# A change to a kernel

A Trainium2 kernel in raw Bass. Each change is traced through the code before it is run; then its result is given, and at the end why.

## The inputs

From the reference program:

~~~python
kernel_name = 'mk_rec_standalone_d1_rec_r8_67ad18'
~~~

The reference program's inputs, by name, type and shape:

~~~text
r_coords: float32 [2048, 10, 2]
r_region_idx: int32 [2048, 10]
r_poi_idx: int32 [2048, 10]
r_car_idx: int32 [2048]
r_week_idx: int32 [2048]
r_time_idx: int32 [2048]
L0_rec_region_tbl: float32 [1250, 8]
L0_rec_poi_tbl: float32 [64, 4]
L0_rec_car_tbl: float32 [62500, 16]
L0_rec_week_tbl: float32 [7, 3]
L0_rec_time_tbl: float32 [1440, 8]
L0_rec_W_rp: float32 [12, 32]
L0_rec_b_rp: float32 [32]
L0_rec_W_co: float32 [2, 8]
L0_rec_b_co: float32 [8]
L0_rec_conv_w: float32 [3, 40, 32]
L0_rec_conv_b: float32 [32]
L0_rec_Wih0: float32 [1024, 59]
L0_rec_Whh0: float32 [1024, 256]
L0_rec_bih0: float32 [1024]
L0_rec_bhh0: float32 [1024]
L0_rec_Wih1: float32 [1024, 256]
L0_rec_Whh1: float32 [1024, 256]
L0_rec_bih1: float32 [1024]
L0_rec_bhh1: float32 [1024]
L0_rec_W1: float32 [256, 512]
L0_rec_b1: float32 [512]
L0_rec_W2: float32 [512, 1024]
L0_rec_b2: float32 [1024]
L0_rec_W3: float32 [1024, 512]
L0_rec_b3: float32 [512]
~~~

## The kernel

This version passes the check below. Parts that the changes do not touch are left out, as marked.

~~~python
from contextlib import ExitStack
import concourse.bass as bass
from concourse import mybir
F32 = mybir.dt.float32
F32R = mybir.dt.float32r
F16 = mybir.dt.float16
BF16 = mybir.dt.bfloat16
I32 = mybir.dt.int32
ALU = mybir.AluOpType
ACT = mybir.ActivationFunctionType
AX = mybir.AxisListType
P = 128
NCOL = 512
# ... lines 14 to 16 left out
DMA = 16
# ... lines 18 to 23 left out
PAIR_WIN = 4
SIDES = 2
POI_PIECES = 5
# ... lines 27 to 29 left out
BIAS_AT = 64
class Cell:
    def __init__(self, layer, t, counts, bank0, before, slots=None, first=False, last=False, batch=None,
                 x_part=None):
        self.layer, self.t, self.first, self.last = layer, t, first, last
# ... lines 35 to 37 left out
        self.opening = False
        self.follows_opening = False
# ... lines 40 to 42 left out
        self.bank0 = bank0
        self.before = before
        self.read_slot, self.write_slot = slots if slots else ((t + 1) % 2, t % 2)
        self.gates = [g for g in GATE_ORDER if not (first and g == GATE_F)]
# ... lines 47 to 64 left out
    return Cell(layer, t, base.counts(layer, t), bank0, before, first=(t == 0), last=(layer == 1 and t == last_t),
                batch=base.batch, x_part=x_part)
def opening_cells(steps):
    base = Base(0, steps, plain)
    first = make_cell(base, 0, 0, 0, None, steps - 1)
    first.opening = True
    second = make_cell(base, 0, 1, 6 % 4, (0, base.tile(1)), steps - 1)
    second.x_part = None
    second.follows_opening = True
    return (first, second) + early_cells(base, steps - 1)
def early_cells(base, last_t):
    bank = 14 % 4
# ... lines 77 to 79 left out
def stages(eng, nbatch, steps):
# ... lines 81 to 83 left out
    def cell(base, layer, t, bank0, before):
        return "cell", make_cell(base, layer, t, bank0, before, last_t)
    def body(n, following):
        reg = plain if isinstance(n, int) else snap
        base = Base(n, steps, reg)
        bank = (14 + 6) % 4
        yield cell(base, 0, 3, bank, (1, base.tile(2)))
        yield cell(base, 1, 2, bank, (0, base.tile(4)))
# ... lines 92 to 96 left out
            yield "cell", Cell(0, t, (tile + 8, half + 2, rec + 2, half + 2), bank, (1, tile), slots=(odd, even),
                               batch=n, x_part=2)
            yield "cell", Cell(1, None, (tile, half, rec, rec + 2), bank, (0, tile + 16), slots=(even, odd))
        yield cell(base, 0, last_t - 1, bank, (1, base.tile(last_t - 2)))
# ... lines 101 to 103 left out
        yield cell(base, 1, last_t - 2, bank, (0, base.tile(last_t)))
        yield cell(base, 0, last_t, bank, (1, base.tile(last_t - 1)))
# ... lines 106 to 111 left out
        before = (0, base.tiles + tiles)
        if following:
            yield "emb_gates", n + 1, 1
            after = Base(n + 1, steps, reg)
            opening = cell(after, 0, 0, bank, (1, base.tile(last_t)))
# ... lines 117 to 139 left out
def build(nc, d):
    B, T, _ = d["r_coords"].shape
    REG, D_REG = d["region_tbl"].shape
    POI, D_POI = d["poi_tbl"].shape
    CAR, D_CAR = d["car_tbl"].shape
    WEEK, D_WEEK = d["week_tbl"].shape
# ... lines 146 to 148 left out
    TAPS, D_NV, D_CONV = d["conv_w"].shape
    D_FEAT = D_REG + D_POI + 2
    D_EMB = D_CAR + D_WEEK + D_TIME
    D_X = D_CONV + D_EMB
    GATES, H = d["Whh0"].shape
    HK = H // P
    M = GATES // P
    D1, D2, D3 = d["W1"].shape[1], d["W2"].shape[1], d["W3"].shape[1]
    K1, K2, O = D1 // P, D2 // P, D3 // P
    STEPS = T - TAPS + 1
    NB = B // NCOL
    GR = NCOL // P
    TT = P // D_CONV
    CH = STEPS // TT
    WIN = (TT + TAPS - 1)
    KF = WIN * D_FEAT
    KP = PAIR_WIN * D_FEAT
    Q = 32
    HALF = NCOL // 2
# ... lines 168 to 173 left out
    with ExitStack() as ctx:
        def sb(name, shape, dt, stack=ctx):
            return stack.enter_context(nc.sbuf_tensor(name, shape, dt))
        def sem(name):
            return ctx.enter_context(nc.semaphore(name))
# ... lines 179 to 182 left out
        week_rows = sb("week_rows", [P, NB * GR, D_WEEK], F32)
# ... lines 184 to 195 left out
        emb_in = sb("emb_in", [P, NCOL], F32R)
        wx_rep = sb("wx_rep", [P, M, 7, Q], F32)
        wx = sb("wx", [3 * Q, GATES], F32R)
        we = sb("we", [P, GATES], F32R)
# ... lines 200 to 217 left out
        with ExitStack() as early:
            PAD = (WIN - TAPS) * D_FEAT
# ... lines 220 to 229 left out
            poi_tbl = sb("poi_tbl", [P, D_POI], F32, early)
            poi_rest = sb("poi_rest", [P, 2, D_POI], F32, early)
            poi_part = sb("poi_part", [P, 3, D_POI], BF16, early)
            poi_block = sb("poi_block", [P, SIDES, 3, D_POI], BF16, early)
# ... lines 234 to 239 left out
            week_tbl = sb("week_tbl", [P, WEEK, D_WEEK], F32, early)
            week_number = sb("week_number", [P, WEEK], F32, early)
            week_hot = sb("week_hot", [P, NB * GR, WEEK], F32, early)
            week_part = sb("week_part", [P, NB * GR, D_WEEK, WEEK], F32, early)
        x_in = sb("x_in", [3 * Q, STEPS, NCOL], F32R)
        emb_gates = sb("emb_gates", [P, M, NCOL], F32)
        gates, cell_c, tanh_c, h_part = [], [], [], []
# ... lines 247 to 268 left out
        acc = ctx.enter_context(nc.psum_tensor("acc", [P, 4, NCOL], F32))
        aux = ctx.enter_context(nc.psum_tensor("aux", [P, 4, NCOL], F32))
        first_idx_in, small_idx_in, later_idx_in = sem("first_idx_in"), sem("small_idx_in"), sem("later_idx_in")
        coords_in, later_coords_in = sem("coords_in"), sem("later_coords_in")
        poi_flat_in, poi_tbl_in = sem("poi_flat_in"), sem("poi_tbl_in")
# ... lines 274 to 277 left out
        week_tbl_in, b1_in = sem("week_tbl_in"), sem("b1_in")
        w1_in, w2_in, w3_in, b3_in = (sem("w1_in"), [sem(f"w2_in{i}") for i in range(W2_PARTS)], sem("w3_in"),
                                       sem("b3_in"))
        rows_first_in = [sem("rows_even_in"), sem("rows_odd_in")]
        rows_in = [sem("rows0_in"), sem("rows1_in")]
        emb_rows_in = sem("emb_rows_in")
        zeroed, proj_zeroed, proj_t_zeroed, block_zeroed = (sem("zeroed"), sem("proj_zeroed"), sem("proj_t_zeroed"),
                                                           sem("block_zeroed"))
        small_zeroed, small_step, small_ready = sem("small_zeroed"), sem("small_step"), sem("small_ready")
        small_turned, small_put = sem("small_turned"), sem("small_put")
# ... lines 288 to 290 left out
        week_step, week_put, week_copied = sem("week_step"), sem("week_put"), sem("week_copied")
# ... lines 292 to 294 left out
        poi_part_step, poi_part_put, poi_block_put = sem("poi_part_step"), sem("poi_part_put"), sem("poi_block_put")
# ... lines 296 to 308 left out
        w12_acc, w12_put = sem("w12_acc"), sem("w12_put")
# ... lines 310 to 316 left out
        emb_turned, emb_act, emb_step, emb_ready = sem("emb_turned"), sem("emb_act"), sem("emb_step"), sem("emb_ready")
# ... lines 318 to 322 left out
        x_put = [sem("x0_put"), sem("x1_put"), sem("x2_put")]
# ... lines 324 to 326 left out
        gate_acc, gate_act = both("gate_acc"), both("gate_act")
# ... lines 328 to 333 left out
        OPENING_TILES = 6
# ... lines 335 to 342 left out
        WX_BANKS = (0, 1, 3, 2)
        SPREAD_BANKS = (0, 1, 3, 2, 0)
        ACC, AUX = ([bank[:, b, :] for b in range(4)] for bank in (acc, aux))
        WH_BANKS = ((AUX[0], AUX[1], ACC[3], AUX[0]), (AUX[2], AUX[0], AUX[3], ACC[3]),
# ... lines 347 to 356 left out
        def x_count(part, n):
            return ((n * 3 + HALVES_DMAS) * DMA, (n * 3 * (TT - 1) + PAIR * HALVES_DMAS) * DMA,
                    (n + 1) * (3 * TT * DMA))[part]
# ... lines 360 to 386 left out
        def _(sp):
# ... lines 388 to 402 left out
            sp.wait_ge(proj_zeroed, 2)
# ... lines 404 to 414 left out
            load(conv_w[TAPS * D_NV:TAPS * D_NV + 1, :, :], d["conv_b"].rearrange("(a s o) -> a s o", a=1, s=1)
                 .to_broadcast([1, TT, D_CONV]), conv_w_in)
            load(week_tbl[:, :, :].rearrange("p w d -> p (w d)"),
                 d["week_tbl"].rearrange("(a w) d -> a (w d)", a=1).partition_broadcast(P)[:, 0, :], week_tbl_in)
# ... lines 419 to 424 left out
                    row = (layer * 2 + i) * M
                    load(bias_nat[row:row + M, :], d[f"{k}{layer}"].rearrange("(m p) -> m p", p=P), bias_loaded)
            load(bias_nat[4 * M:BIASES, :], d["b2"].rearrange("(k p) -> k p", p=P), bias_loaded)
            load(w3[:, :, :], d["W3"].rearrange("(k p) n -> p k n", p=P), w3_in)
            load(b3_row[:, :], d["b3"].rearrange("(a n) -> a n", a=1).partition_broadcast(P)[:, 0, :], b3_in)
# ... lines 430 to 435 stand in the diff
                sp.wait_ge(conv_hi_put, chunk_of(n, c) + 1)
                sp.wait_ge(conv_lo_put, chunk_of(n, c) + 1)
                for k in range(TT):
                    t = c * TT + k
                    put_x(sp, t, slice(k * D_CONV, (k + 1) * D_CONV), slice(c * NCOL, (c + 1) * NCOL),
                          slice(0, NCOL), x_put[0 if t == 0 else c + 1])
            put_chunk(0, 1)
            out_rows = d["out"].rearrange("(n g p) o -> p n g o", p=P, g=GR)
            for stage in stages(sp, NB, STEPS):
# ... lines 445 to 447 left out
                elif kind == "head":
                    n = stage[1]
                    for g in range(GR):
                        sp.wait_ge(y_put, n * GR + g + 1)
                        sp.dma_start(out_rows[:, n, g, :], y[:, g, :]).then_inc(y_out, DMA)
                    sp.wait_ge(y_out, (n + 1) * GR * DMA)
                    sp.sem_inc(y_free, 1)
            sp.wait_ge(y_out, NB * GR * DMA)
        @block.gpsimd
        def _(pool):
# ... lines 458 to 462 left out
            for side in range(SIDES):
                if side:
                    pool.wait_ge(number_ready, side)
                nc.gpsimd.iota(poi_number[side * POI:(side + 1) * POI, :], pattern=[[0, 1]], base=0,
                               channel_multiplier=1, allow_small_or_imprecise_dtypes=True).then_inc(number_ready, 1)
            pool.wait_ge(number_ready, SIDES)
            nc.gpsimd.memset(poi_spread_f[:, :, :], 0.0).then_inc(poi_spread_step, 1)
            for side in range(SIDES):
                half = poi_spread_f[:, :, side * POI:(side + 1) * POI]
                pool.wait_ge(poi_spread_step, side + 1)
                nc.gpsimd.affine_select(out=half, in_=half, compare_op=ALU.not_equal, fill=1.0,
                                        base=-side * POI_PIECES, pattern=[[-1, POI_PIECES], [0, POI]],
                                        channel_multiplier=1).then_inc(poi_spread_step, 1)
            pool.wait_ge(poi_spread_step, 1 + SIDES)
            nc.gpsimd.tensor_copy(poi_spread[:, :, :], poi_spread_f[:, :, :]).then_inc(poi_spread_ready, 1)
            nc.gpsimd.iota(week_number[:, :], pattern=[[1, WEEK]], base=0, channel_multiplier=0,
                           allow_small_or_imprecise_dtypes=True).then_inc(week_number_ready, 1)
            nc.gpsimd.memset(proj_t[:, :], 0.0).then_inc(proj_t_zeroed, 1)
            nc.gpsimd.memset(poi_block[:, :, :, :], 0.0).then_inc(block_zeroed, 1)
            nc.gpsimd.memset(wx_rep[:, :, 3:7, D_EMB:Q], 0.0).then_inc(wx_copied, 1)
            nc.gpsimd.memset(emb[:, :, 0, D_EMB:Q], 0.0).then_inc(zeroed, 1)
            pool.wait_ge(zeroed, 1)
            def pace(n, cells):
                base = Base(n - 1, STEPS, plain)
                for layer, t in cells:
                    begin, tiles = (base.tile(t), 8) if t < STEPS else (Base(n, STEPS, plain).tile(t - STEPS),
# ... lines 489 to 494 stand in the diff
                    if tiles is not None:
                        at = next(tiles, None)
                        if at is not None:
                            pool.wait_ge(gate_acc[at[0]], at[1])
                def gather(k, out, rows, landed):
                    wait_tile()
                    pool.indirect_dma_start(out, None, tables[k], bass.IndirectOffsetOnAxis(ap=rows, axis=0)
                                            ).then_inc(landed, DMA)
                def gather_steps(begin, end, poi, landed):
                    for t in range(begin, end):
                        for g in range(GR):
                            gather("region", feat[:, g, t, 0:D_REG], idx["region"][:, n * GR + g, t:t + 1], landed)
                            if poi:
                                gather("poi", feat[:, g, t, D_REG:D_REG + D_POI],
                                       idx["poi"][:, n * GR + g, t:t + 1], landed)
# ... lines 510 to 512 left out
                                          ).then_inc(coords_put, 1)
                def gather_emb(begin, end):
                    for g in range(begin, end):
                        for k, at, cols in (("car", CAR_AT, slice(0, D_CAR)),
                                            ("time", TIME_AT, slice(D_CAR + D_WEEK, D_EMB))):
# ... lines 518 to 525 stand in the diff
                    pool.wait_ge(emb_rows_in, (n + 1) * (2 * GR * DMA))
                    nc.gpsimd.tensor_copy(emb[:, :, 1:4, :],
                                          emb[:, :, 0, :].unsqueeze(2).to_broadcast([P, GR, 3, Q])
# ... lines 529 to 542 stand in the diff
                        landed = rows_in[0 if t < WIN else 1]
                        gather_steps(t, t + 1, False, landed)
                        pool.wait_ge(landed, (t - (PAIR_WIN if t < WIN else WIN) + 1) * GR * DMA)
                else:
                    for c in range(CH):
# ... lines 548 to 555 left out
                    rows = GR * (2 + 2 * WIN)
                    tiles = (begun[i * len(begun) // rows] for i in range(rows))
# ... lines 558 to 564 left out
        def _(act):
# ... lines 566 to 606 left out
            def put_wx_hi():
                for b in range(4):
                    act.wait_ge(wx_acc, b + 1)
                    out, rows = (wx, 3 * Q) if b < 2 else (we, 4 * Q)
# ... lines 611 to 737 left out
        def _(dve):
# ... lines 739 to 744 left out
            for at, rows in ((CAR_AT, CAR), (TIME_AT, TIME), (DAY_AT, WEEK)):
                nc.vector.memset(small_rows[at:at + Q, 0:1], float(rows)).then_inc(small_step, 1)
                nc.vector.memset(small_rows[at:at + Q, 1:2], float(rows - 1)).then_inc(small_step, 1)
            dve.sem_inc(gate_sum, OPENING_TILES)
            dve.sem_inc(y_free, 1)
            def indices(i, k, rows, groups, loaded):
                dve.wait_ge(*loaded)
                raw, wrap = idx_raw[k][:, groups, :], idx_wrap[:, groups, :]
                nc.vector.tensor_scalar(wrap, raw, 0.0, float(rows), ALU.is_lt, ALU.mult).then_inc(idx_step, 1)
                dve.wait_ge(idx_step, 2 * i + 1)
                nc.vector.tensor_tensor(wrap, wrap, raw, ALU.add).then_inc(idx_step, 1)
                dve.wait_ge(idx_step, 2 * i + 2)
                nc.vector.tensor_scalar(idx[k][:, groups, :], wrap, 0.0, float(rows - 1), ALU.max, ALU.min
                                        ).then_inc(idx_ready, 1)
            def small_indices():
                dve.wait_ge(small_idx_in, 3 * DMA)
                dve.wait_ge(small_step, 6)
                nc.vector.tensor_scalar(small_wrap[:, :], small_raw[:, :], 0.0, small_rows[:, 0:1], ALU.is_lt, ALU.mult
                                        ).then_inc(small_step, 1)
                dve.wait_ge(small_step, 7)
                nc.vector.tensor_tensor(small_wrap[:, :], small_wrap[:, :], small_raw[:, :], ALU.add
                                        ).then_inc(small_step, 1)
                dve.wait_ge(small_step, 8)
                nc.vector.tensor_scalar(small_wrap[:, :], small_wrap[:, :], 0.0, small_rows[:, 1:2], ALU.max, ALU.min
                                        ).then_inc(small_ready, 1)
# ... lines 770 to 791 stand in the diff
                                        apply_absolute_value=True).then_inc(row_max_done, 1)
            def row_scales(layer):
                steps = 0
                dve.wait_ge(row_max_done, (1, 3)[layer])
                if layer == 1:
# ... lines 797 to 806 left out
                nc.vector.tensor_scalar(row_scale[:, layer, :].bitcast(I32), bits, -1.0, float(SCALE_FROM),
                                        ALU.mult, ALU.add).then_inc(prep, 1)
                nc.vector.tensor_scalar(unscale[:, layer, :].bitcast(I32), bits, float(-UNSCALE_BY), None,
                                        ALU.add).then_inc(prep, 1)
# ... lines 811 to 816 left out
            def put_wh_lo(i, begin=0, end=len(QUARTERS)):
                for a in range(begin, end):
# ... lines 819 to 821 left out
                    nc.vector.tensor_tensor(wh[:, i, LO, k, cols], WH_BANKS[i][a], wh[:, i, HI, k, cols],
                                            ALU.subtract).then_inc(wh_lo_put, 1)
            def put_wx_lo():
                for b in range(4):
                    out, rows = (wx, 3 * Q) if b < 2 else (we, 4 * Q)
                    cols = slice(b % 2 * NCOL, (b % 2 + 1) * NCOL)
                    dve.wait_ge(wx_hi_put, b + 1)
                    nc.vector.tensor_tensor(out[2 * Q:rows, cols], aux[2 * Q:rows, WX_BANKS[b], :],
                                            out[2 * Q:rows, cols].bitcast(F32), ALU.subtract).then_inc(wx_lo_put, 1)
# ... lines 831 to 839 left out
            def add_biases():
# ... lines 841 to 843 left out
                nc.vector.tensor_copy(b2_col[:, :], acc[:, 2, 4 * M:BIASES]).then_inc(b2_put, 1)
# ... lines 845 to 847 left out
            def add_head_bias():
                dve.wait_ge(w12_put, K2)
                dve.wait_ge(b2_put, 1)
                nc.vector.tensor_tensor(b12[:, :], w12_t[:, :, H], b2_col[:, :], ALU.add).then_inc(b12_ready, 1)
            def sum_head_bias():
# ... lines 853 to 856 left out
                for k in range(1, K2):
                    dve.wait_ge(head_sum_step, k)
                    nc.vector.scalar_tensor_tensor(head_sum[:, :], w3[:, k, :], b12[:, k:k + 1], head_sum[:, :],
                                                   ALU.mult, ALU.add).then_inc(head_sum_step, 1)
            def put_head_lo(a):
                dve.wait_ge(head_hi_put, a + 1)
                nc.vector.tensor_tensor(w_head[:, LO, a, :], head_bank, w_head[:, HI, a, :].bitcast(F32),
                                        ALU.subtract).then_inc(head_low_put, 1)
            def put_w1():
                dve.wait_ge(w1_turned, 2)
                nc.vector.tensor_copy(w1_t[:, 2:4, 0:H], acc[:, 1, :].rearrange("p (k a) -> p k a", k=2)
                                      ).then_inc(w1_put, 1)
            def poi_indices():
                dve.wait_ge(poi_flat_in, DMA)
                nc.vector.tensor_scalar(poi_wrap[:, :], poi_flat[:, :], 0.0, float(POI), ALU.is_lt, ALU.mult
                                        ).then_inc(poi_step, 1)
                dve.wait_ge(poi_step, 1)
                nc.vector.tensor_tensor(poi_wrap[:, :], poi_wrap[:, :], poi_flat[:, :], ALU.add).then_inc(poi_step, 1)
                dve.wait_ge(poi_step, 2)
                nc.vector.tensor_scalar(poi_row[:, :], poi_wrap[:, :], 0.0, float(POI - 1), ALU.max, ALU.min
                                        ).then_inc(poi_row_put, 1)
            def poi_one_hot(begin, end):
                dve.wait_ge(number_ready, SIDES)
                columns = poi_hot[:, :, :].rearrange("p b t -> p (b t)")
                for i in range(begin, end):
# ... lines 882 to 903 stand in the diff
                nc.vector.tensor_copy(poi_sum[:, :, :, :], rows[:, :, :, 2, :]).then_inc(poi_sum_step, 1)
                dve.wait_ge(poi_sum_step, 1)
                nc.vector.tensor_tensor(poi_sum[:, :, :, :], poi_sum[:, :, :, :], rows[:, :, :, 1, :], ALU.add
                                        ).then_inc(poi_sum_step, 1)
                dve.wait_ge(poi_sum_step, 2)
                groups = GR // SIDES
                for side in range(SIDES):
                    nc.vector.tensor_tensor(feat[:, side * groups:(side + 1) * groups, :, D_REG:D_REG + D_POI],
                                            poi_sum[:, :, side, :].rearrange("p (g t) f -> p g t f", g=groups),
                                            rows[:, :, side, 0, :].rearrange("p (g t) f -> p g t f", g=groups),
                                            ALU.add).then_inc(poi_put, 1)
            def elu(chunk, cols, out, free):
                dve.wait_ge(tanh_done, chunk + 1)
                nc.vector.tensor_scalar(neg_part[:, cols], tanh_part[:, cols], -1.0, 1.0, ALU.mult, ALU.add
# ... lines 918 to 921 left out
                nc.vector.scalar_tensor_tensor(neg_part[:, cols], tanh_part[:, cols], 2.0, neg_part[:, cols],
                                               ALU.mult, ALU.mult).then_inc(elu_step, 1)
# ... lines 924 to 928 left out
                for part, count in free:
                    dve.wait_ge(x_put[part], count)
# ... lines 931 to 933 left out
                nc.vector.tensor_tensor(conv_lo[:, c, to], relu_part[:, cols], conv_hi[:, c, to].bitcast(F32),
                                        ALU.subtract).then_inc(conv_lo_put, 1)
            def split_emb(n):
                dve.wait_ge(emb_act, n + 1)
                dve.wait_ge(emb_step, n + 1)
                for q in (1, 3):
                    rows = slice(q * Q, (q + 1) * Q)
                    nc.vector.tensor_tensor(emb_in[rows, :], emb_tanh[rows, :], emb_in[rows, :].bitcast(F32),
                                            ALU.subtract).then_inc(emb_ready, 1)
# ... lines 943 to 999 left out
            def cell(s):
                layer = s.layer
                if s.first and layer == 0:
                    sums(s, 0)
                    if s.left is not None:
                        update_h(s.left, 1, 1)
                    update_c(s, layer, 0)
                    sums(s, 1)
                    update_c(s, layer, 1)
                    update_h(s, layer, 0)
                    update_h(s, layer, 1)
                elif layer == 0:
                    update_c(s, layer, 0)
                    update_c(s, layer, 1)
                    update_h(s, layer, 0)
                    update_h(s, layer, 1)
                else:
                    update_c(s, layer, 0)
                    update_h(s, layer, 0)
                    update_c(s, layer, 1)
                    if not s.leaves:
                        update_h(s, layer, 1)
            def add_y(n, begin, end):
                if begin == 0:
                    dve.wait_ge(y_free, n + 1)
                for g in range(begin, end):
                    dve.wait_ge(y_acc, n * GR + g + 1)
                    nc.vector.tensor_tensor(y[:, g, :], aux[:, g, :], b_head[:, :], ALU.add).then_inc(y_put, 1)
            def final_cell(s):
                for p, (j, cols) in enumerate(FINAL_PARTS):
# ... lines 1030 to 1033 left out
                    dve.wait_ge(gate_act[1], acts + 2)
                    nc.vector.tensor_tensor(ig[:, j, cols], i_gate, g_gate, ALU.mult).then_inc(ig_done[1], 1)
                    if p == 2:
                        add_y(NB - 1, 0, GR // 2)
                    dve.wait_ge(gate_act[1], acts + 3)
                    nc.vector.tensor_tensor(c, f_gate, c, ALU.mult).then_inc(fc_done[1], 1)
                    dve.wait_ge(ig_done[1], s.rec + (p + 1))
                    dve.wait_ge(fc_done[1], s.rec + (p + 1))
                    nc.vector.tensor_tensor(c, c, ig[:, j, cols], ALU.add).then_inc(c_done[1], 1)
                    dve.wait_ge(gate_act[1], acts + 4)
                    dve.wait_ge(tanh_c_done[1], s.half + (p + 1))
                    hi = h_last[:, HI, j, cols]
                    nc.vector.tensor_tensor(hi, o_gate, th, ALU.mult).then_inc(last_step, 1)
                    nc.vector.tensor_tensor(h_full[:, j, cols], o_gate, th, ALU.mult).then_inc(last_step, 1)
                    dve.wait_ge(last_step, FINAL_LAST + p * 2 + 2)
                    nc.vector.tensor_tensor(h_last[:, LO, j, cols], h_full[:, j, cols], hi.bitcast(F32), ALU.subtract
                                            ).then_inc(h_done[1], 1)
            indices(0, "region", REG, slice(0, GR), (first_idx_in, DMA))
            put_w1()
            small_indices()
            poi_indices()
            row_maxima(0)
# ... lines 1056 to 1064 stand in the diff
            put_band()
            put_conv_bias()
            row_scales(1)
# ... lines 1068 to 1074 stand in the diff
            put_head_lo(0)
            first, second, third, fourth, fifth = opening_cells(STEPS)
            update_c(first, 0, 0)
            copy_emb_gates(0, 2)
            update_c(first, 0, 1)
            copy_emb_gates(2, 4)
            update_h(first, 0, 0)
            copy_emb_gates(4, EMB_BY_DVE)
            update_h(first, 0, 1)
            add_head_bias()
            put_head_lo(1)
            elu(1, slice(0, HALF), (0, slice(HALF, NCOL)), ())
            dve.wait_ge(emb_gates_f_put, M - EMB_BY_DVE)
            cell(second)
# ... lines 1089 to 1101 left out
            nc.vector.tensor_tensor(b_head[:, :], aux[:, 0, :], b3_row[:, :], ALU.add).then_inc(head_bias_put, 1)
# ... lines 1103 to 1119 left out
        def _(pe):
            def product_w12(m):
# ... lines 1122 to 1124 left out
                for k in range(K1):
                    mm = nc.tensor.matmul(acc[:, (m + 2) % 4, 0:H + 1], w2[:, k, m * P:(m + 1) * P], w1_t[:, k, :],
                                          start=(k == 0), stop=(k == K1 - 1))
                mm.then_inc(w12_acc, 1)
            def turn_wh(i, free, begin=0):
                for a, ready in enumerate(free, begin):
# ... lines 1131 to 1134 left out
                    for b in range(4):
                        m = 4 * q + b
                        mm = nc.tensor.transpose(WH_BANKS[i][a][:, b * P:(b + 1) * P],
                                                 w_nat[i][:, m, k * P:(k + 1) * P], ident[:, :])
                    mm.then_inc(wh_acc, 1)
            def turn_wx(free):
                pe.wait_ge(wx_copied, 3)
                for b in range(4):
                    first_copy, copies = (0, 3) if b < 2 else (3, 4)
                    pe.wait_ge(*free[b])
                    for i in range(4):
                        m = b % 2 * 4 + i
                        mm = nc.tensor.transpose(aux[0:copies * Q, WX_BANKS[b], i * P:(i + 1) * P],
# ... lines 1148 to 1154 left out
            def turn_proj():
                rows, cols = BIAS_AT + 1, TAPS * D_NV + 1
# ... lines 1157 to 1163 left out
            def band():
                pe.wait_ge(proj_put, 2)
                pe.wait_ge(conv_w_in, 2 * DMA)
                for s in range(TT):
                    at = PAD - s * D_FEAT
                    mm = nc.tensor.matmul(aux[0:KF, 0, s * D_CONV:(s + 1) * D_CONV], proj_t[:, at:at + KF],
# ... lines 1170 to 1183 left out
            def poi_rows():
# ... lines 1185 to 1187 left out
                for g in range(GR // SIDES):
                    for t in range(T):
                        at = (g * T + t) * width
                        mm = nc.tensor.matmul(aux[:, 2, at:at + width], poi_hot[:, g * P:(g + 1) * P, t],
# ... lines 1192 to 1194 left out
            def product_head(a, begin=0, end=K2):
                pe.wait_ge(w3_in, DMA)
                if begin == 0:
                    pe.wait_ge(wh_lo_put, 2) if a == 0 else pe.wait_ge(head_low_put, 1)
                pe.wait_ge(w12_put, K2)
                for k in range(begin, end):
                    mm = nc.tensor.matmul(head_bank, w12_t[:, k, a * P:(a + 1) * P], w3[:, k, :],
                                          start=(k == 0), stop=(k == K2 - 1))
                if end == K2:
                    mm.then_inc(head_acc, 1)
# ... lines 1205 to 1209 left out
            def turn_steps(out, begin, steps, done):
                for g in range(GR):
                    mm = nc.tensor.transpose(out[0:steps * D_FEAT, g * P:(g + 1) * P],
                                             feat[:, g, begin:begin + steps, :].rearrange("p t f -> p (t f)"),
                                             ident[:, :])
                mm.then_inc(done, 1)
            def turn_emb(out):
                for g in range(GR):
                    mm = nc.tensor.transpose(out[:, g * P:(g + 1) * P],
                                             emb[:, g, :, :].rearrange("p q f -> p (q f)"), ident[:, :])
                mm.then_inc(emb_turned, 1)
            def conv_pair(s):
                for half in range(2):
                    mm = nc.tensor.matmul(aux[half * 2 * D_CONV:(half + 1) * 2 * D_CONV, 3, 0:HALF],
                                          conv_band[0:KP, 0:2 * D_CONV], feat_t[0:KP, s, half * HALF:(half + 1) * HALF],
                                          start=True, stop=True)
                mm.then_inc(conv_acc, 1)
# ... lines 1227 to 1234 left out
            def emb_products_first(begin, end):
                for i in range(begin, end):
# ... lines 1237 to 1239 left out
                    nc.tensor.matmul(aux[:, bank, :], we[:, m * P:(m + 1) * P], emb_in[:, :],
                                     start=True, stop=True).then_inc(emb_gates_acc, 1)
            def cell(s):
                layer = s.layer
                own_w = 2 * layer
                if s.follows_opening:
                    pe.wait_ge(x_second_put, HALVES_DMAS * DMA)
                if s.x_part is not None:
                    pe.wait_ge(x_put[s.x_part], x_count(s.x_part, s.batch))
                for j in range(HK):
                    for g in s.gates:
                        m = g * HK + j
                        rows = slice(m * P, (m + 1) * P)
# ... lines 1253 to 1262 stand in the diff
                        else:
# ... lines 1264 to 1273 stand in the diff
                                    pe.wait_ge(h_done[0], s.half + (c + 1))
                                for a, b in ((HI, HI), (HI, LO), (LO, HI)):
                                    mm = nc.tensor.matmul(bank, wh[:, 1, a, c, rows],
                                                          h_part[0][:, s.write_slot, b, c, :],
                                                          start=(c == 0 and a == b == HI),
                                                          stop=(s.first and c == HK - 1 and a == LO))
                        if not s.first:
                            for c in range(HK):
                                if opens:
                                    pe.wait_ge(h_done[layer], s.half + (c - 1 + (ahead if layer == 1 else 0)))
                                for a, b in ((HI, HI), (HI, LO), (LO, HI)):
                                    mm = nc.tensor.matmul(bank, wh[:, own_w, a, c, rows],
# ... lines 1286 to 1291 stand in the diff
                    j, cols = FINAL_PARTS[p]
                    m = s.gates[i] * HK + j
                    return acc[:, (s.bank0 + place) % 4, cols], cols, slice(m * P, (m + 1) * P)
                def inputs(place):
                    bank, cols, rows = at(place)
                    if place >= 4:
                        pe.wait_ge(acc_read[1], s.tile + (place - 3))
                    else:
                        before_layer, before_end = s.before
                        pe.wait_ge(acc_read[before_layer], before_end + (place - 3))
                    for c in range(HK):
                        if place == 0:
                            pe.wait_ge(h_done[0], s.half + (c + 1))
                        for a, b in ((HI, HI), (HI, LO), (LO, HI)):
                            nc.tensor.matmul(bank, wh[:, 1, a, c, rows], h_part[0][:, s.write_slot, b, c, cols],
                                             start=(c == 0 and a == b == HI), stop=False)
                def recurrent(place):
                    bank, cols, rows = at(place)
                    for c in range(HK):
                        if place == 0:
                            pe.wait_ge(h_done[1], s.half + (c - 1 + ahead))
                        for a, b in ((HI, HI), (HI, LO), (LO, HI)):
                            mm = nc.tensor.matmul(bank, wh[:, 2, a, c, rows], h_part[1][:, s.read_slot, b, c, cols],
                                                  start=False, stop=(c == HK - 1 and a == LO))
                    mm.then_inc(gate_acc[1], 1)
# ... lines 1317 to 1359 left out
            for k in range(K1):
                for a in range(HK):
                    mm = nc.tensor.transpose(acc[:, k // 2, (k % 2 * HK + a) * P:(k % 2 * HK + a + 1) * P],
                                             w1_nat[:, a, k * P:(k + 1) * P], ident[:, :])
                if k % 2 == 1:
                    mm.then_inc(w1_turned, 1)
# ... lines 1366 to 1375 left out
            pe.wait_ge(poi_hot_put, POI_PIECES)
# ... lines 1377 to 1381 left out
            turn_wx([(band_put, 1), (conv_bias_put, 1), (poi_hot_put, POI_PIECES), (poi_put, SIDES)])
            turn_wh(0, [(wx_lo_put, 1), (wx_lo_put, 2), (w12_put, 6)])
            for even_odd in range(2):
                pe.wait_ge(rows_first_in[even_odd], 2 * GR * DMA)
            pe.wait_ge(poi_put, SIDES)
            pe.wait_ge(coords_first_put, 1)
            pe.wait_ge(w12_put, K2)
            turn_steps(acc[:, 1, :], 0, PAIR_WIN, first_turned)
            turn_wh(0, [(wh_lo_put, 1)], begin=3)
            turn_biases()
            pe.wait_ge(first_turned_put, 1)
            pe.wait_ge(wx_lo_put, 3)
# ... lines 1394 to 1407 stand in the diff
            product_head(1, 2, 4)
            pe.wait_ge(rows_in[0], rows_count(0, 0))
            pe.wait_ge(gate_act[0], 4)
            turn_steps(acc[:, 3, :], PAIR, PAIR_WIN, turned[0])
            emb_products_first(6, M)
            product_head(1, 4, K2)
# ... lines 1414 to 1416 left out
            cell(second)
            turn_wh(2, [(emb_gates_put, 5), (emb_gates_f_put, 1), (head_low_put, HK), (relu_done, 2)])
            third, fourth, fifth = others
            cell(third)
# ... lines 1421 to 1429 left out
            for stage in stages(pe, NB, STEPS):
# ... lines 1431 to 1443 left out
                elif kind == "emb_gates":
                    n, part = stage[1:]
                    if part == 0:
                        pe.wait_ge(emb_ready, (n + 1) * 2)
# ... lines 1448 to 1457 left out
                elif kind == "head" and not isinstance(stage[1], int):
                    n = stage[1]
                    for c in range(HK):
                        pe.wait_ge(h_done[1], n * (HK * STEPS) + (ahead + HK * STEPS + c - 1))
                        for g in range(GR):
                            for a, b in ((HI, HI), (HI, LO), (LO, HI)):
                                mm = nc.tensor.matmul(aux[:, g, :], h_last[:, a, c, g * P:(g + 1) * P],
# ... lines 1465 to 1486 left out
~~~

## The check

Each version is built for the chip and then run in the instruction-level simulator with its race detector on. The run must end, and the outputs must be finite and agree with the reference within bounds. A version can fail by a data race, a semaphore race, a deadlock, NaN or inf, wrong values, a read of memory that it has not written, or a refusal by the build. The simulator fills memory that was never written with NaN and refuses most reads of bytes that still belong to an earlier tile. The race detector takes semaphore waits and drains, with what follows from them, as order. Queue order serves between TensorE's matmuls and transposes, except in the row-tile case below; on another engine it does not order a compute instruction's write after an earlier compute instruction's read, whatever the distance. It also counts as data races, when nothing orders them, two engines on one PSUM bank and 32-partition quadrant, reads included; two matmuls from different row tiles of one tiling mode into one bank and quadrant; and two Pool instructions in which different Q7 cores both read or both write the same 16 partitions, the cores being counted from each operand's start partition. A wait on an engine's compute instruction covers its earlier compute instructions. Most reads of SBUF or PSUM bytes last written under another tensor's name are refused, padding included.

## Change 1, to the kernel above

~~~diff
--- before.py
+++ after.py
@@ -430,6 +430,7 @@
             load(idx_raw["region"][:, GR:NB * GR, :], rows_of("r_region_idx", GR, NB * GR), later_idx_in)
             load(idx_raw["poi"][:, GR:NB * GR, :], rows_of("r_poi_idx", GR, NB * GR), later_idx_in)
             load(coords[:, GR:NB * GR, :], coord_rows[:, GR:NB * GR, :], later_coords_in)
+            sp.wait_ge(week_put, 1)
             for s in range(2):
                 put_pair(sp, s)
             def put_chunk(n, c):
@@ -489,6 +490,35 @@
                                                                         6 if t == STEPS else 8)
                     for k in range(tiles):
                         yield layer, begin + k + 1
+            def week_lookup():
+                rows = [P, NB * GR, D_WEEK, WEEK]
+                pool.wait_ge(week_step, 1)
+                pool.wait_ge(week_tbl_in, DMA)
+                nc.gpsimd.tensor_tensor(week_part[:, :, :, :], week_hot[:, :, :].unsqueeze(2).to_broadcast(rows),
+                                        week_tbl[:, :, :].rearrange("p w d -> p d w").unsqueeze(1).to_broadcast(rows),
+                                        ALU.mult).then_inc(week_step, 1)
+                pool.wait_ge(week_step, 2)
+                nc.gpsimd.tensor_copy(week_rows[:, :, :], week_part[:, :, :, 0]).then_inc(week_step, 1)
+                for day in range(1, WEEK):
+                    pool.wait_ge(week_step, day + 2)
+                    nc.gpsimd.tensor_tensor(week_rows[:, :, :], week_rows[:, :, :], week_part[:, :, :, day], ALU.add
+                                            ).then_inc(week_step if day + 1 < WEEK else week_put, 1)
+            def poi_parts():
+                pool.wait_ge(poi_tbl_in, SIDES * DMA)
+                rest = poi_tbl
+                for k in range(3):
+                    nc.gpsimd.tensor_copy(poi_part[:, k, :], rest[:, :] if k == 0 else poi_rest[:, k - 1, :]
+                                          ).then_inc(poi_part_put, 1)
+                    if k < 2:
+                        pool.wait_ge(poi_part_put, k + 1)
+                        nc.gpsimd.tensor_tensor(poi_rest[:, k, :], rest[:, :] if k == 0 else poi_rest[:, k - 1, :],
+                                                poi_part[:, k, :], ALU.subtract).then_inc(poi_part_step, 1)
+                        pool.wait_ge(poi_part_step, k + 1)
+                pool.wait_ge(block_zeroed, 1)
+                pool.wait_ge(poi_part_put, 3)
+                for side in range(SIDES):
+                    rows = slice(side * POI, (side + 1) * POI)
+                    nc.gpsimd.tensor_copy(poi_block[rows, side, :, :], poi_part[rows, :, :]).then_inc(poi_block_put, 1)
             for n in range(NB):
                 tiles = None
                 def wait_tile():
@@ -518,8 +548,7 @@
                             at += n * GR + g
                             gather(k, emb[:, g, 0, cols], small_idx[:, at:at + 1], emb_rows_in)
                 def copy_emb():
-                    if n == 0:
-                        pool.wait_ge(week_put, 1)
+                    pool.wait_ge(week_put, 1)
                     nc.gpsimd.tensor_copy(emb[:, :, 0, D_CAR:D_CAR + D_WEEK], week_rows[:, n * GR:(n + 1) * GR, :]
                                           ).then_inc(week_copied, 1)
                     pool.wait_ge(week_copied, n + 1)
@@ -529,14 +558,18 @@
                                           ).then_inc(emb_copied, 1)
                 if n == 0:
                     pool.wait_ge(idx_ready, 1)
-                    for t in range(PAIR_WIN):
-                        if t:
-                            pool.wait_ge(rows_first_in[(t - 1) % 2], ((t + 1) // 2) * GR * DMA)
-                        gather_steps(t, t + 1, False, rows_first_in[t % 2])
-                    pool.wait_ge(small_put, 1)
+                    gather_steps(0, 1, False, rows_first_in[0])
+                    poi_parts()
+                    gather_steps(1, 2, False, rows_first_in[1])
+                    pool.wait_ge(rows_first_in[0], GR * DMA)
+                    pool.wait_ge(w12_put, 4)
+                    gather_steps(2, 3, False, rows_first_in[0])
+                    week_lookup()
+                    pool.wait_ge(rows_first_in[1], GR * DMA)
+                    gather_steps(3, 4, False, rows_first_in[1])
+                    pool.wait_ge(rows_first_in[0], 2 * GR * DMA)
+                    gather_emb(0, 2)
                     pool.wait_ge(rows_first_in[1], 2 * GR * DMA)
-                    gather_emb(0, 2)
-                    pool.wait_ge(emb_rows_in, GR * DMA)
                     gather_emb(2, GR)
                     copy_emb()
                     for t in range(PAIR_WIN, T):
@@ -770,22 +803,13 @@
             def put_small():
                 dve.wait_ge(small_turned, 1)
                 nc.vector.tensor_copy(small_idx[:, :], aux[:, 2, 0:SMALL]).then_inc(small_put, 1)
-            def week_lookup():
-                rows = [P, NB * GR, D_WEEK, WEEK]
+            def week_one_hot():
                 dve.wait_ge(small_put, 1)
                 dve.wait_ge(week_number_ready, 1)
                 nc.vector.tensor_tensor(week_hot[:, :, :], small_idx[:, DAY_AT:DAY_AT + NB * GR].unsqueeze(2)
                                         .to_broadcast([P, NB * GR, WEEK]),
                                         week_number[:, :].unsqueeze(1).to_broadcast([P, NB * GR, WEEK]),
                                         ALU.is_equal).then_inc(week_step, 1)
-                dve.wait_ge(week_step, 1)
-                dve.wait_ge(week_tbl_in, DMA)
-                nc.vector.tensor_tensor(week_part[:, :, :, :], week_hot[:, :, :].unsqueeze(2).to_broadcast(rows),
-                                        week_tbl[:, :, :].rearrange("p w d -> p d w").unsqueeze(1).to_broadcast(rows),
-                                        ALU.mult).then_inc(week_step, 1)
-                dve.wait_ge(week_step, 2)
-                nc.vector.tensor_reduce(week_rows[:, :, :], week_part[:, :, :, :], AX.X, ALU.add
-                                        ).then_inc(week_put, 1)
             def row_maxima(i):
                 dve.wait_ge(w_in[i], DMA)
                 nc.vector.tensor_reduce(row_max[:, i, :], w_nat[i][:, :, :], AX.X, ALU.max,
@@ -882,22 +906,6 @@
                     dve.wait_ge(poi_spread_acc, i + 1)
                     nc.vector.tensor_scalar(columns[:, i * NCOL:(i + 1) * NCOL], spread_bank(i), poi_number[:, 0:1], None,
                                             ALU.is_equal).then_inc(poi_hot_put, 1)
-            def poi_parts():
-                dve.wait_ge(poi_tbl_in, SIDES * DMA)
-                rest = poi_tbl
-                for k in range(3):
-                    nc.vector.tensor_copy(poi_part[:, k, :], rest[:, :] if k == 0 else poi_rest[:, k - 1, :]
-                                          ).then_inc(poi_part_put, 1)
-                    if k < 2:
-                        dve.wait_ge(poi_part_put, k + 1)
-                        nc.vector.tensor_tensor(poi_rest[:, k, :], rest[:, :] if k == 0 else poi_rest[:, k - 1, :],
-                                                poi_part[:, k, :], ALU.subtract).then_inc(poi_part_step, 1)
-                        dve.wait_ge(poi_part_step, k + 1)
-                dve.wait_ge(block_zeroed, 1)
-                dve.wait_ge(poi_part_put, 3)
-                for side in range(SIDES):
-                    rows = slice(side * POI, (side + 1) * POI)
-                    nc.vector.tensor_copy(poi_block[rows, side, :, :], poi_part[rows, :, :]).then_inc(poi_block_put, 1)
             def put_poi():
                 dve.wait_ge(poi_acc, 1)
                 rows = aux[:, 2, 0:GR * T * 3 * D_POI].rearrange("p (r s q f) -> p r s q f", s=SIDES, q=3, f=D_POI)
@@ -1056,9 +1064,8 @@
             row_scales(0)
             put_small()
             scale_wx()
-            poi_one_hot(0, 3)
-            poi_parts()
-            poi_one_hot(3, POI_PIECES)
+            week_one_hot()
+            poi_one_hot(0, POI_PIECES)
             row_maxima(1)
             put_poi()
             row_maxima(2)
@@ -1068,7 +1075,6 @@
             put_wx_lo()
             put_wh_lo(0)
             add_biases()
-            week_lookup()
             elu(0, slice(0, HALF), (0, slice(0, HALF)), ())
             put_wh_lo(1)
             split_emb(0)
@@ -1253,10 +1259,7 @@
                         bank = acc[:, s.bank(j, g), :]
                         place = s.place(j, g)
                         opens = place == 0
-                        if s.opening:
-                            if place >= 4:
-                                pe.wait_ge(gate_act[0], place - 3)
-                        elif s.follows_opening and place < 4:
+                        if s.follows_opening and place < 4:
                             pe.wait_ge(gate_act[0], place + 3)
                         elif place >= 4:
                             pe.wait_ge(acc_read[layer], s.tile + (place - 3))
@@ -1264,10 +1267,7 @@
                             before_layer, before_end = s.before
                             pe.wait_ge(acc_read[before_layer], before_end + (place - 3))
                         if layer == 0:
-                            mm = nc.tensor.matmul(bank, wx[:, rows], x_in[:, s.t, :], start=True,
-                                                  stop=s.first and not s.opening)
-                            if s.opening:
-                                mm = nc.tensor.matmul(bank, we[:, rows], emb_in[:, :], start=False, stop=True)
+                            mm = nc.tensor.matmul(bank, wx[:, rows], x_in[:, s.t, :], start=True, stop=s.first)
                         else:
                             for c in range(HK):
                                 if opens:
@@ -1286,6 +1286,28 @@
                                                           h_part[layer][:, s.read_slot, b, c, :],
                                                           start=False, stop=(c == HK - 1 and a == LO))
                         mm.then_inc(gate_acc[layer], 1)
+            def opening_cell(s):
+                def at(place):
+                    j, i = divmod(place, len(s.gates))
+                    m = s.gates[i] * HK + j
+                    return acc[:, s.bank0 + place % 4, :], slice(m * P, (m + 1) * P)
+                def inputs(place):
+                    bank, rows = at(place)
+                    if place >= 4:
+                        pe.wait_ge(gate_act[0], place - 3)
+                    nc.tensor.matmul(bank, wx[:, rows], x_in[:, s.t, :], start=True, stop=False)
+                def embeddings(place):
+                    bank, rows = at(place)
+                    nc.tensor.matmul(bank, we[:, rows], emb_in[:, :], start=False, stop=True).then_inc(gate_acc[0], 1)
+                pe.wait_ge(x_put[0], x_count(0, 0))
+                for place in range(4):
+                    inputs(place)
+                pe.wait_ge(emb_ready, 2)
+                for place in range(4):
+                    embeddings(place)
+                for place in range(4, OPENING_TILES):
+                    inputs(place)
+                    embeddings(place)
             def final_cell(s):
                 def at(place):
                     p, i = divmod(place, len(s.gates))
@@ -1394,14 +1416,16 @@
             conv_pair(0)
             product_head(0, 0, K2 // 2)
             turn_wh(1, [(wx_lo_put, 4), (wh_lo_put, 4), (relu_done, 1), (wh_lo_put, 3)])
+            product_head(0, K2 // 2, K2 - 2)
             pe.wait_ge(emb_copied, 1)
             turn_emb(acc[:, 0, :])
-            product_head(0, K2 // 2, K2)
+            product_head(0, K2 - 2, K2)
             first, second, *others = opening_cells(STEPS)
-            pe.wait_ge(emb_ready, 2)
             pe.wait_ge(bias_ready, 1)
             pe.wait_ge(wh_lo_put, 8)
-            cell(first)
+            pe.wait_ge(emb_act, 1)
+            pe.wait_ge(emb_step, 1)
+            opening_cell(first)
             emb_products_first(0, 3)
             product_head(1, 0, 2)
             emb_products_first(3, 6)
~~~

### Trace

1. Hunks in order.
- SP gets `sp.wait_ge(week_put, 1)` before `put_pair`, whose DMAs fill `x_in`.
- Pool gains `week_lookup` (`week_part`, `week_rows`, `week_step`, `week_put`) and `poi_parts` (`poi_part`, `poi_rest`, `poi_block` and their semaphores).
- `copy_emb` waits on `week_put` for every n.
- The first gathers get `poi_parts` and `week_lookup` between them. They lose the `small_put` and mid `emb_rows_in` waits and gain `w12_put` 4.
- DVE loses both bodies, keeps `week_one_hot`, and moves it before `poi_one_hot(0, POI_PIECES)`.
- PE's `cell` loses its opening branches, and `opening_cell` replaces them over acc banks 0 to 3.
- `product_head(0, ...)` is cut at K2-2. The `emb_ready` wait moves inside `opening_cell`, and `emb_act` and `emb_step` are waited instead.

2. Counts of `week_step`, with WEEK being the seven days. DVE's one-hot makes 1. Pool waits 1, and the product makes 2. Pool waits 2, and the copy makes 3. Day 1 waits `day + 2` = 3 and makes 4; day 3 waits 5 and makes 6; day 5 waits 7 and makes 8; day 6 waits 8 and increments `week_put`. Every increment depends on the one before it, so no wait can be met by a different one. Each in-place add follows the completion of the last. The sum over a one-hot is exact in any order, so values hold.

3. Are the Pool operands legal? All are in SBUF. `week_part` and both broadcast inputs have the partition dimension plus three, the shapes the Vector instruction took. The `poi_part` copies cast fp32 to bf16, and the subtraction mixes the two. None touches PSUM, which the Trainium skill's PSUM page forbids to GpSimd.

4. `poi_parts` by hand.
- k=0: the copy makes `poi_part_put` 1, wait 1, rest 0 makes `poi_part_step` 1, wait 1.
- k=1: the copy reads rest 0 and makes 2, wait 2, rest 1 makes 2, wait 2.
- k=2: the copy makes 3.
- Then `block_zeroed` 1 and `poi_part_put` 3 are waited.

`poi_tbl` is covered by `poi_tbl_in`. The memset of `poi_block` precedes and is waited.

5. The Q7 core mapping is the awkward place. `poi_number[side * POI:...]` is used over all rows with two sides, so POI is 64 if the sides fill 128 partitions. The side 1 block copy starts at partition 64, so its cores 0 to 3 serve partitions 64 to 127, while full-width instructions use cores 4 to 7 there. Before it, the wait for `poi_part_put` 3 covers every earlier Pool instruction. Side 0 uses other partitions, so the two copies do not meet.

6. After it, the next full-width Pool compute instruction is the `week_part` product. The GPSIMD page says consecutive Pool instructions are no barrier between cores. Which waits stand between? `rows_first_in[0]` at GR belongs to gather 0, issued before the copies. `week_step` 1 comes from DVE, which does not wait on the block there. `week_tbl_in` is loaded by SP, and the remaining one is `pool.wait_ge(w12_put, 4)`. It orders the copy if PE issues those w12 products after `poi_rows`, which needs the blocks. `turn_wx` and `turn_wh(0, ...)` follow straight on and the latter waits `w12_put` 6, so the products sit in left-out lines 1366 to 1381. Their order against `poi_rows` is not printed. This place stays open, neither shown faulty nor shown closed.

7. Can the `w12_put` wait deadlock? PE's first demand for gathered rows is `rows_first_in` at 2*GR, after `turn_wh(0, ...)` has already needed `w12_put` 6. What PE needs earlier from Pool is `ident`, the zeroed `proj_t`, `poi_block`, `wx_copied`, the spread and the numbers. All are issued before Pool's wait. DVE's `put_poi` needs `poi_acc`, which needs only the blocks and one-hots. No cycle appears.

8. Does SP's wait deadlock? `week_put` needs `week_tbl_in`, loaded earlier on SP, and the weight loads precede too. `week_one_hot` needs `small_put` from the DVE line above it. SP's `put_pair` is not needed for any of them.

9. Gather semaphores. Gather 2 is issued after `rows_first_in[0]` reaches GR*DMA, and gather 3 after `rows_first_in[1]` reaches GR*DMA. Both later waits ask 2*GR*DMA, the full total. `emb_rows_in` is now waited only at 2*GR*DMA, after all eight DMAs. Their reads of `small_idx` are ordered: the one-hot waited `small_put`, and Pool waited `week_step` 1. The memset of `emb` is covered by `zeroed`.

10. Early-scope memory is reused by `x_in`. Pool now reads `week_part`, as DVE did before. The `x_in` DMAs wait `week_put`. `emb_gates` follows the embedding products, `emb_ready` and `copy_emb`, hence `week_put`. Buffers in lines 247 to 268 come after both; their addresses are not printed. The gather of step 3 follows the waited `week_step` 8, so by the conv stage only the last day's add could still be open.

11. `opening_cell`. Places 0 to 3 open banks 0 to 3 with start=True in separate banks, then the embeddings accumulate. Place 4 waits `gate_act` 1 and re-opens bank 0; place 5 waits 2 and re-opens bank 1. Three gates by two halves is six tiles, in the same j-then-gate order. The order of `gate_acc` increments is unchanged.

12. Are the banks free when inputs come before `emb_ready`? Bank 0 held `turn_emb`; `split_emb` waited the same `emb_act` and `emb_step`, and PE now waits both. Bank 1 is covered by `first_turned_put`, bank 2 by `bias_ready`, and bank 3 by `wh_lo_put` 8. `x_in` is covered by `x_put[0]` at `x_count(0, 0)`, and `emb_in` by `emb_ready` 2 before the first embedding. `x_put[0]` needs `conv_pair(0)` and `elu(0, ...)`, both ahead of it.

13. `product_head` in pieces 0 to K2//2, to K2-2, to K2 covers each k once, with start at 0 and the increment only at K2. `turn_emb` between them uses acc bank 0, and the other splits already interleaved work.

14. Weighing. Counts, bank reuse and dependencies close. The riskiest new access is the block copy from partition 64 followed by full-width Pool work, which rests on `pool.wait_ge(w12_put, 4)` and unseen PE order. A lesser risk is the aliasing of early buffers, closed for `x_in` by `sp.wait_ge(week_put, 1)`. The forecast is a pass, with a data race as the alternative.

Verdict before the run: it passes the check (chance of passing: 66 in 100).

### Result

The version failed with a data race.

~~~text
RaceCondition: Serialization hazard (Pool instruction with Q7 core 4 reading SBUF partitions 64-79 then Pool instruction with Q7 core 0 reading SBUF partitions 64-79): the earlier instruction completes at semaphore $124 >= 64 and engine Pool has only waited for $124 >= 0 when the current instruction issues; two Q7 cores both reading, or both writing, the same 16 SBUF partitions at the same time can corrupt data and hang the Pool engine (seen on trn2 hardware). Make the Pool engine wait for the earlier instruction's completion before it issues the current one.
Earlier instruction:
I-280 :  PL DMACopy out=[dt.float32@feat_set+420:[[560, 128], [1, 8]]] in=[dt.float32@in_L0_rec_region_tbl_set:[[8, 1250], [1, 8]], dt.int32@region_idx_set+30:[[160, 128], [1, 1]], R[Pool_last_index_278]] queue=qPoolDynamic mode=Copy oob_is_err=True cce_op=AluOpType.bypass single_packet=False ant_dge_precooked=False  update:S[rows_even_in]+=16
Current instruction:
I-294 :  PL TensorCopy out=[dt.bfloat16@poi_block_set+1548:[[24, 64], [1, 12]]] in=[dt.bfloat16@poi_part_set+768:[[12, 64], [1, 12]]]  update:S[poi_block_put]++1
~~~

## Trying a fix

The earlier instruction, I-280, increments `rows_even_in`. Its index offset 30 is three groups of ten steps, so it is the last of the four step 0 gathers, complete at GR*DMA = 64; Pool has waited for 0. Core 4 reads its index rows at partitions 64-79. I-294 is the side 1 block copy, starting at partition 64, so core 0 reads them. `poi_part_put` 3 covers compute instructions, not the gather's completion. Calling `poi_parts()` after `gather_steps(0, 1, ...)` set this off. This repair waits for all four gathers before the blocks. The mirror slip follows: step 1's gathers come straight after that copy, so they need `poi_block_put` at SIDES. Waiting at these two places keeps the change's order of gathers and parts.

~~~diff
--- before.py
+++ after.py
@@ -517,4 +517,5 @@
                 pool.wait_ge(block_zeroed, 1)
                 pool.wait_ge(poi_part_put, 3)
+                pool.wait_ge(rows_first_in[0], GR * DMA)
                 for side in range(SIDES):
                     rows = slice(side * POI, (side + 1) * POI)
@@ -561,4 +562,5 @@
                     gather_steps(0, 1, False, rows_first_in[0])
                     poi_parts()
+                    pool.wait_ge(poi_block_put, SIDES)
                     gather_steps(1, 2, False, rows_first_in[1])
                     pool.wait_ge(rows_first_in[0], GR * DMA)
~~~

The first wait counts exactly the four step 0 gathers, and step 2's increments come after it. The second counts both block copies and also closes what step 6 left open before the full-width week product. Both waits are met by work Pool has already issued, so they add no deadlock. The remaining risk is a second fault that this one hid, most likely in reuse of early buffers at addresses that are not printed. Chance of passing: 82 in 100.

The patched version passed the check.

The run confirms that both waits together remove the reported race and build no deadlock; the patched version was not run on a chip. It cures the fault: Pool holds the block copies until the step 0 gathers land, and step 1's gathers until the copies finish. That overlap is given up. The wait on `poi_block_put` was not tested alone, so its need rests on the code. The older `rows_first_in[0]` wait before step 2 is now redundant. Only the side 1 copy needs the first wait: the side 0 copy starts at partition 0, so its cores are those that the gathers use there, and holding it back as well is more than the fault asks.

## Why change 1 failed

Deciding rule, from the message and the GPSIMD page: consecutive Pool instructions are no barrier between Q7 cores, so Pool must wait for the earlier one's completion where different cores both read, or both write, the same 16 partitions, even if the bytes differ. An indirect gather completes at its own semaphore. Before the change the block copies ran on the Vector engine, which has no Q7 cores. The message says that the overlap can corrupt data and hang Pool on trn2, so a chip is exposed to harm; not run.

The trace in hindsight. Step 5 had the right place and mapping, then closed it with "the wait for `poi_part_put` 3 covers every earlier Pool instruction". Listing the waits between `gather_steps(0, 1, False, rows_first_in[0])` and the copy would have shown none on that gather's semaphore.

Step 6 called the `week_part` product the next full-width compute work to check and so passed over `gather_steps(1, 2, False, rows_first_in[1])`, which comes sooner and reads index columns on all partitions. It also left the pair of block copy and `week_part` product open; in the patched version the wait on `poi_block_put` closes both. Step 14 then named that copy the riskiest access but rested it on `w12_put`, a wait that comes after it.

To carry over. When a compute instruction starting at a partition other than 0 moves onto Pool, check it against the Pool instructions on both sides that may still be in flight with it, indirect gathers included. Where different Q7 cores would both read, or both write, the same 16 partitions, or one would read what another wrote, Pool must have waited for the earlier instruction's completion. For a gather that means its own completion semaphore, a wait that follows from it, or an explicit drain on Pool; a wait on a later compute copy does not stand for it.
